# A change to a kernel

A Trainium2 kernel in raw Bass. Each change is traced through the code before it is run; then its result is given, and at the end why.

## The inputs

The reference program's inputs, by name, type and shape:

~~~text
x: float32 [8, 1024, 256]
adj: float32 [8, 1024, 1024]
L0_gnn_W: float32 [256, 512]
L1_gnn_Wv: float32 [256, 256]
L1_gnn_bv: float32 [256]
L1_gnn_aw: float32 [512, 1]
L1_gnn_ab: float32 [1]
L1_gnn_Wk: float32 [3, 256, 256]
L1_gnn_bk: float32 [3, 256]
L2_gnn_W1: float32 [256, 256]
L2_gnn_b1: float32 [256]
L2_gnn_W2: float32 [256, 256]
L2_gnn_b2: float32 [256]
L2_gnn_W3: float32 [256, 256]
L2_gnn_b3: float32 [256]
L3_gnn_Wq: float32 [256, 256]
L3_gnn_bq: float32 [256]
L3_gnn_Wk: float32 [256, 256]
L3_gnn_bk: float32 [256]
L3_gnn_Wv: float32 [256, 256]
L3_gnn_bv: float32 [256]
L3_gnn_Wo: float32 [256, 256]
L3_gnn_bo: float32 [256]
~~~

## The kernel

This version passes the check below. Parts that the changes do not touch are left out, as marked.

~~~python
from contextlib import ExitStack
import concourse.bass as bass
from concourse import mybir
F32 = mybir.dt.float32
F32R = mybir.dt.float32r
ALU = mybir.AluOpType
ACT = mybir.ActivationFunctionType
AX = mybir.AxisListType
P = 128
def build_program(nc: bass.Bass, d: dict, out: bass.AP):
    B, N, F = d["x"].shape
    NT = N // P
    FT = F // P
    HALVES = N // 512
    TPH = NT // HALVES
    H = 8
    HD = F // H
    G = P // HD
    UNITS = NT * H
    EPS_DEG, EPS_ROW, EPS_LN = 1e-6, 1e-12, 1e-5
    SLOPE = 0.2
    LAG = 2
    QSCALE = 2.0 * HD ** -0.5
    STACK = 3 * HD
    COPIES = 2 * G * HALVES
    W_L0X, W_L0G, W_K0, W_K1, W_K2, W_G1, W_G2, W_G3, W_Q, W_K, W_V, W_O = range(12)
    BLOCKS = NT // 2
    PAIRS = NT // 2
# ... lines 29 to 33 left out
    TP_ORDER = TP_L0 + TP_L1 + sum([x_units(layer, half) for layer in (2, 3) for half in range(HALVES)], [])
    tp = {unit: n for n, unit in enumerate(TP_ORDER)}
    TP_UNITS = len(TP_ORDER)
    def banks_of(n, unit):
        if n < len(TP_L0):
            return ((4, 5, 2, 3)[n % 4],)
        if unit[0] == "al":
            return ((6, 7), (4, 5))[unit[1] % 2]
        return (4 + n % 2,)
    BANKS = [banks_of(n, unit) for n, unit in enumerate(TP_ORDER)]
    FREED = [max([m + 1 for m in range(n) if set(BANKS[m]) & set(BANKS[n])], default=0) for n in range(TP_UNITS)]
    QK = [(1, 0, 0), (1, 1, 0), (0, 0, 0), (1, 0, 1), (1, 1, 1), (0, 1, 0), (0, 0, 1), (0, 1, 1)]
    PR_ORDER = ([("g", k) for k in range(PAIRS)] + [("layer 0", t) for t in range(NT)] +
# ... lines 47 to 50 left out
    pr = {unit: n for n, unit in enumerate(PR_ORDER)}
    PR_UNITS = len(PR_ORDER)
# ... lines 53 to 55 left out
    x3_d = nc.dram_tensor("x3_spill", [NT, P, F], F32, kind="Internal").ap()
    t_d = nc.dram_tensor("t_spill", [2, NT, P, N], F32, kind="Internal").ap()
    with ExitStack() as ctx:
        def sb(name, shape, dt=F32, stack=ctx):
            return stack.enter_context(nc.sbuf_tensor(name, shape, dt))
        def sem(name):
            return ctx.enter_context(nc.semaphore(name))
# ... lines 63 to 79 left out
        xn = sb("xn", [P, NT, F])
# ... lines 81 to 108 left out
            st_bb = sb("st_bb", [P, 2, FT, P], F32, s)
            st_bk = sb("st_bk", [3, F], F32, s)
            st_row = sb("st_row", [1, 2, F], F32, s)
            st_ab = sb("st_ab", [1, 2], F32, s)
        ctx.enter_context(nc.sbuf_tensor("t_area", [P, 2 * NT * N], F32))
        with ExitStack() as s:
            xt_hi = sb("xt_hi", [P, FT, N], F32R, s)
            xt_lo = sb("xt_lo", [P, FT, N], F32R, s)
            u_hi = sb("u_hi", [P, NT * F], F32R, s)
            u_lo = sb("u_lo", [P, NT * F], F32R, s)
        RSLOTS, P0SLOTS, P1SLOTS = 3, 7, 8
        with ExitStack() as s:
            pt_0 = sb("pt_0", [P, P0SLOTS, TPH, P], F32, s)
            pt_1 = sb("pt_1", [P, P1SLOTS - 2, TPH, P], F32, s)
            c_f = sb("c_f", [P, 2, P], F32, s)
            c_hi = sb("c_hi", [P, 2, P], F32R, s)
            c_lo = sb("c_lo", [P, 2, P], F32R, s)
            rbc = sb("rbc", [P, 2, P], F32, s)
            xr = sb("xr", [P, 2, F], F32, s)
        ctx.enter_context(nc.sbuf_tensor("u_area", [P, 4 * NT * F], F32))
        with ExitStack() as s:
            r = sb("r", [P, RSLOTS, N], F32, s)
            pt_2 = sb("pt_2", [P, 2, TPH, P], F32, s)
        with ExitStack() as s:
            al_area = sb("al_area", [P, 4, N], F32, s)
        with ExitStack() as s:
            sj_row = sb("sj_row", [P, N], F32, s)
            ev = sb("ev", [P, 2, N], F32, s)
        with ExitStack() as s:
            qk0_hi = sb("qk0_hi", [P, 2, N], F32R, s)
            qk0_lo = sb("qk0_lo", [P, 2, N], F32R, s)
        with ExitStack() as s:
            y = sb("y", [P, 4, F], F32, s)
        ctx.enter_context(nc.sbuf_tensor("r_area", [P, 4 * N], F32))
        ps = ctx.enter_context(nc.psum_tensor("ps", [P, 8, 512], F32))
        ACC, TP, PR = 0, 4, 6
        uh = u_hi[:, :].rearrange("p (t f) -> p t f", f=F)
        ul = u_lo[:, :].rearrange("p (t f) -> p t f", f=F)
        f32 = lambda ap: ap.bitcast(F32)
        al = lambda t: al_area[:, 1 + t % 3, :]
        def p_half(u, half):
            if half == 0:
                return pt_0[:, u % P0SLOTS, :, :]
            k = u % P1SLOTS
            return pt_1[:, k, :, :] if k < P1SLOTS - 2 else pt_2[:, k - (P1SLOTS - 2), :, :]
        set_in = sem("set_in")
        set_const = sem("set_const")
        set_pe = sem("set_pe")
        set_act = sem("set_act")
        set_dve = sem("set_dve")
        adj_in = [sem(f"adj_in{t}") for t in range(NT)]
        x_in = [sem(f"x_in{h}") for h in range(2)]
        passed = sem("passed")
        drained = sem("drained")
        t_out = sem("t_out")
        t_in = [sem(f"t_in{k}") for k in range(BLOCKS)]
        tp_full = sem("tp_full")
        tp_hi = sem("tp_hi")
# ... lines 167 to 173 left out
        pr_free = sem("pr_free")
# ... lines 175 to 196 left out
        ln_done = sem("ln_done")
# ... lines 198 to 208 left out
        p_act = sem("p_act")
        p_dve = sem("p_dve")
        ctx_half = sem("ctx_half")
        ctx_done = sem("ctx_done")
# ... lines 213 to 215 left out
        c_raw = sem("c_raw")
# ... lines 217 to 221 left out
        def tp_bank(n):
            return ps[:, BANKS[n][0], :]
        def nth(b, per, n):
            return b * per + n
        def qk_place(part, staged, kept):
            ft, m, half = part
            return (staged[:, m * N + half * 512:m * N + (half + 1) * 512] if ft == 1 else
                    kept[:, m, half * 512:(half + 1) * 512])
        def copies_place(n):
            h, m, half = n // 4, n // 2 % 2, n % 2
            return (q_stack, k_stack)[m][0:STACK, h, half * 512:(half + 1) * 512]
        def tp_x(layer, half):
            return tp["x", layer, half, 0]
        def tp_a(layer, j):
            return tp["adj", j, 0]
        def al_pair(t):
            first = BANKS[tp["al", t]][0]
            return ps[:, first:first + 2, :].rearrange("p h (j i) -> p (h j) i", i=P)
        AF_L0, AF_P2, AF_C1, AF_C2, AF_C3, AF_PER = 0, NT, 2 * NT, 2 * NT + 4, 2 * NT + 8, 3 * NT + 8
        U_G, U_V, U_Z, U_C, U_PER = 0, 4, 4 + PAIRS, 4 + 2 * PAIRS, 4 + 5 * PAIRS
        LN_PER = 4 * NT
        block = ctx.enter_context(nc.Block())
        @block.sync
        def _(sp):
# ... lines 246 to 264 left out
            for h in range(2):
                sp.dma_start(xn[:, TPH * h:TPH * (h + 1), :], x_d[0, :, TPH * h:TPH * (h + 1), :]).then_inc(x_in[h], 16)
            for t in range(NT):
                sp.dma_start(adjn[:, t, :], adj_d[0, t]).then_inc(adj_in[t], 16)
            def element(b, last):
# ... lines 270 to 274 left out
                for k in range(BLOCKS):
                    at = slice(2 * k * P, 2 * (k + 1) * P)
                    sp.wait_ge(acc_full, nth(b, AF_PER, AF_P2 + 2 * k + 2))
                    for n, kept in enumerate((t_hi, t_lo)):
                        sp.dma_start(f32(kept[:, :, at]), t_d[n, :, :, at].rearrange("j p n -> p j n")).then_inc(t_in[k], 16)
                for t in range(NT):
                    sp.wait_ge(ln_done, nth(b, LN_PER, 2 * NT + t + 1))
                    sp.dma_start(x3_d[t], xn[:, t, :]).then_inc(spilled, 16)
                for g in range(G):
                    rows = slice(HD * g, HD * (g + 1))
                    for n in range(2):
                        if g == 0:
                            sp.wait_ge(pr_free, nth(b, PR_UNITS, pr["qk", (1, n, 1)] + 1))
                        at = slice(n * N, (n + 1) * N)
                        hi, lo = f32(u_hi[rows, at]), f32(u_lo[rows, at])
                        stack = q_stack if n == 0 else k_stack
                        for part, src in enumerate((hi, hi, lo) if n == 0 else (lo, hi, hi)):
                            sp.dma_start(f32(stack[HD * part:HD * (part + 1), G + g, :]), src).then_inc(stacked[g], 16)
                for g in range(G):
                    sp.wait_ge(stacked[g], nth(b, 16 * 6, 16 * 6))
                for t in range(NT):
                    if t == 0:
                        sp.wait_ge(spilled, nth(b, 16 * NT, 16 * NT))
                    if t >= 2:
                        store(b, t - 2)
                        sp.wait_ge(out_done[t % 2], nth(b, 8 * NT, 16 * (t // 2)))
                    sp.dma_start(xr[:, t % 2, :], x3_d[t]).then_inc(xr_in[t % 2], 16)
                    if not last:
                        sp.wait_ge(masked, nth(b, UNITS, H * (t + 1)))
                        sp.dma_start(adjn[:, t, :], adj_d[b + 1, t]).then_inc(adj_in[t], 16)
                if not last:
                    sp.wait_ge(ctx_done, nth(b, 2 * NT, 2 * NT))
                    for h in range(2):
                        sp.dma_start(xn[:, TPH * h:TPH * (h + 1), :],
                                     x_d[b + 1, :, TPH * h:TPH * (h + 1), :]).then_inc(x_in[h], 16)
                store(b, NT - 2)
                store(b, NT - 1)
# ... lines 312 to 314 left out
            def store(b, t):
                sp.wait_ge(ln_done, nth(b, LN_PER, 3 * NT + t + 1))
                sp.dma_start(out_d[b, t], xr[:, t % 2, :]).then_inc(out_done[t % 2], 16)
# ... lines 318 to 320 left out
        SET_LOADS = 16 * (1 + 1 + 3 + 5 + 2 + 2 + 4 + 4)
        @block.gpsimd
        def _(pool):
# ... lines 324 to 331 left out
            def layer_norm(b, layer):
                for t in range(NT):
                    norm_tile(b, layer, t)
            def norm_tile(b, layer, t):
                k = t % 4
                pool.wait_ge(stat_ready, nth(b, LN_PER, layer * NT + t + 1))
                pool.tensor_tensor(vare[:, k:k + 1], mv[:, k, 1:2], eps_ln[:, :], ALU.add).then_inc(var_ready, 1)
                pool.tensor_tensor(nmean[:, k:k + 1], zero[:, :], mv[:, k, 0:1], ALU.subtract).then_inc(neg_mean, 1)
                pool.wait_ge(var_ready, nth(b, LN_PER, layer * NT + t + 1))
                pool.tensor_tensor(rstd[:, k:k + 1], vare[:, k:k + 1], expo[:, 0:1], ALU.pow).then_inc(rstd_ready, 1)
                pool.wait_ge(neg_mean, nth(b, LN_PER, layer * NT + t + 1))
                pool.wait_ge(rstd_ready, nth(b, LN_PER, layer * NT + t + 1))
                pool.tensor_tensor(shift[:, k:k + 1], nmean[:, k:k + 1], rstd[:, k:k + 1],
                                   ALU.mult).then_inc(shift_ready, 1)
            for b in range(B):
# ... lines 347 to 349 left out
                for u in range(UNITS + 13):
# ... lines 351 to 360 left out
                    if u < UNITS:
                        pool.wait_ge(masked, nth(b, UNITS, u + 1))
                        if u >= 4:
                            pool.wait_ge(exp_done, nth(b, UNITS, u - 3))
# ... lines 365 to 367 left out
        def _(pe):
            def three(dst, a_hi, a_lo, b_hi, b_lo, first, last, check=False):
                pe.matmul(dst, a_hi, b_hi, start=first, stop=False, skip_group_check=check)
                pe.matmul(dst, a_hi, b_lo, start=False, stop=False, skip_group_check=check)
                return pe.matmul(dst, a_lo, b_hi, start=False, stop=last, skip_group_check=check)
# ... lines 373 to 403 left out
            def tp_wait(b, n):
                if FREED[n]:
                    pe.wait_ge(tp_free, nth(b, TP_UNITS, FREED[n]))
# ... lines 407 to 419 left out
            def transpose_adj(b, layer, j):
                for half in range(HALVES):
                    n = tp_a(layer, j) + half
                    tp_wait(b, n)
                    for t in range(TPH):
                        i = TPH * half + t
                        if layer == 0 and j == 0:
                            pe.wait_ge(adj_in[i], nth(b, 16, 16))
                        last = pe.transpose(tp_bank(n)[:, t * P:(t + 1) * P],
                                            adjn[:, i, j * P:(j + 1) * P], ident)
                    last.then_inc(tp_full, 1)
            def transpose_alpha(b, t):
                pe.wait_ge(al_ready, nth(b, NT, t + 1))
                if t == 0:
                    pe.wait_ge(pr_free, nth(b, PR_UNITS, pr["si", 1] + 1))
                tp_wait(b, tp["al", t])
                for j in range(NT):
                    last = pe.transpose(al_pair(t)[:, j, :], al(t)[:, j * P:(j + 1) * P], ident)
                last.then_inc(tp_full, 1)
            def project(dst, w, rows, a_hi=xt_hi, a_lo=xt_lo):
                for ft in range(FT):
                    last = three(dst, a_hi[:, ft, rows * P:(rows + 1) * P], a_lo[:, ft, rows * P:(rows + 1) * P],
                                 w_hi[:, w, ft, :], w_lo[:, w, ft, :], ft == 0, ft == FT - 1)
                return last
            def pr_bank(b, n):
                if n >= 2 and PR_ORDER[n - 2][0] == "z":
                    pe.wait_ge(pr_act, nth(b, NT + PAIRS, NT + PR_ORDER[n - 2][1] + 1))
                elif n >= 2 and PR_ORDER[n - 2][0] == "layer 0":
                    pe.wait_ge(pr_act, nth(b, NT + PAIRS, PR_ORDER[n - 2][1] + 1))
                elif n >= 2:
                    pe.wait_ge(pr_free, nth(b, PR_UNITS, n - 1))
                return ps[:, PR + n % 2, :]
            def project_pairs(b, name, w, rows_ready, pairs=range(PAIRS)):
                for k in pairs:
                    pe.wait_ge(*rows_ready(k))
                    dst = pr_bank(b, pr[name, k])
                    for s in range(2):
                        last = project(dst[:, s * F:(s + 1) * F], w, 2 * k + s)
                    last.then_inc(pr_full, 1)
            def rows_wait(b, name, j):
                if j % 2 == 0:
                    if name == "z":
                        pe.wait_ge(u_ready, nth(b, PAIRS, j // 2 + 1))
                    else:
                        pe.wait_ge(pr_free, nth(b, PR_UNITS, pr[name, j // 2] + 1))
            def transposed_product(dst, ft, j, half, first, last):
                return three(dst, uh[:, j, ft * P:(ft + 1) * P], ul[:, j, ft * P:(ft + 1) * P],
                             t_hi[:, j, half * 512:(half + 1) * 512], t_lo[:, j, half * 512:(half + 1) * 512],
                             first, last)
            def repeated(w, ft):
                return w[:, ft, 0:1].broadcast_to([P, P])
            def si_columns(b, half):
                dst = pr_bank(b, pr["si", half])
                for t in range(TPH):
                    rows = slice((TPH * half + t) * P, (TPH * half + t + 1) * P)
                    for ft in range(FT):
                        for part in (xt_hi, xt_lo):
                            last = pe.matmul(dst[:, 2 * t:2 * t + 2], part[:, ft, rows], wsi_pair[:, ft, :],
                                             start=(ft == 0 and part is xt_hi), stop=(ft == FT - 1 and part is xt_lo))
                last.then_inc(pr_full, 1)
            def xt_wait(b, layer):
                return lambda k: (tp_free, nth(b, TP_UNITS, tp_x(layer, k // (PAIRS // 2)) + 2))
            def row_product(b, t, af):
                name, k = {AF_L0: ("g", 0), AF_P2: ("z", NT), AF_C3: ("conv 2", 2 * NT)}[af]
                if t >= 4:
                    pe.wait_ge(acc_free, nth(b, 3 * NT, k + t - 3))
                for j in range(NT):
                    if t == 0:
                        rows_wait(b, name, j)
                    if t == 0 and af == AF_L0:
                        pe.wait_ge(tp_free, nth(b, TP_UNITS, tp_a(0, j) + 2))
                    last = three(ps[:, ACC + t % 4, 0:F], t_hi[:, j, t * P:(t + 1) * P], t_lo[:, j, t * P:(t + 1) * P],
                                 uh[:, j, :], ul[:, j, :], j == 0, j == NT - 1)
                last.then_inc(acc_full, 1)
            def stack_copies(b, n):
                h, m, half = n // 4, n // 2 % 2, n % 2
                if n >= 4:
                    pe.wait_ge(copies_dve if n % 2 else copies_act, nth(b, COPIES // 2, n // 2 - 1))
                at = slice(half * 512, (half + 1) * 512)
                block = lambda k, count: placer[:, (4 * h + k) * HD:(4 * h + k + count) * HD]
                dst = ps[0:STACK, ACC + n % 4, :]
                if m == 0:
                    pe.matmul(dst, block(2, 3), qk0_hi[:, 0, at], start=True, stop=False)
                    last = pe.matmul(dst, block(0, 3), qk0_lo[:, 0, at], start=False, stop=True)
                else:
                    pe.matmul(dst, block(1, 3), qk0_hi[:, 1, at], start=True, stop=False)
                    last = pe.matmul(dst, block(3, 3), qk0_lo[:, 1, at], start=False, stop=True)
                last.then_inc(copies_full, 1)
            def scores(b, u):
                qt, h = divmod(u, H)
                if u == 0:
                    pe.wait_ge(copies_act, nth(b, COPIES // 2, COPIES // 2))
                    pe.wait_ge(copies_dve, nth(b, COPIES // 2, COPIES // 2))
                if G <= u < 2 * G:
                    pe.wait_ge(stacked[u - G], nth(b, 16 * 6, 16 * 6))
                if u >= 2:
                    pe.wait_ge(masked, nth(b, UNITS, u - 1))
                for half in range(HALVES):
                    last = pe.matmul(ps[:, 2 * (u % 2) + half, :], q_stack[0:STACK, h, qt * P:(qt + 1) * P],
                                     k_stack[0:STACK, h, half * 512:(half + 1) * 512], start=True, stop=True)
                last.then_inc(s_full, 1)
            def transpose_p(b, u):
                pe.wait_ge(exp_done, nth(b, UNITS, u + 1))
                for half in range(HALVES):
                    if u >= 1:
                        pe.wait_ge(p_dve if half == 0 else p_act, nth(b, UNITS, u))
                    for t in range(TPH):
                        last = pe.transpose(ps[:, TP + half, t * P:(t + 1) * P],
                                            r[:, u % RSLOTS, (TPH * half + t) * P:(TPH * half + t + 1) * P], ident)
                    last.then_inc(p_full, 1)
            def context(b, grp, kts):
                qt, g = divmod(grp, 2)
                for kt in kts:
                    if kt == 0:
                        pe.wait_ge(p_dve, nth(b, UNITS, G * grp + G))
                        if grp == 0:
                            pe.wait_ge(pr_free, nth(b, PR_UNITS, PR_UNITS))
                        elif g == 0:
                            pe.wait_ge(c_raw, nth(b, NT, qt))
                    if kt == TPH:
                        pe.wait_ge(p_act, nth(b, UNITS, G * grp + G))
                    for hh in range(G):
                        h = g * G + hh
                        last = pe.matmul(ps[HD * hh:HD * (hh + 1), 6, g * P:(g + 1) * P],
                                         xn[:, kt, h * HD:(h + 1) * HD], p_half(grp * G + hh, kt // TPH)[:, kt % TPH, :],
                                         start=(kt == 0), stop=(kt == NT - 1), tile_position=(0, HD * hh))
                    if kt == TPH - 1:
                        last.then_inc(ctx_half, 1)
                    if kt == NT - 1:
                        last.then_inc(ctx_done, 1)
            def spread_denominators(b, qt):
                pe.wait_ge(rp_ready, nth(b, NT, qt + 1))
                if qt >= 1:
                    pe.wait_ge(h_sum, nth(b, NT, qt))
                for g in range(2):
                    for hh in range(G):
                        h = g * G + hh
                        last = pe.matmul(ps[HD * hh:HD * (hh + 1), 7, g * P:(g + 1) * P],
                                         rprow[:, qt % 2, h:h + 1].broadcast_to([P, HD]), ident[:, :],
                                         start=True, stop=True, tile_position=(0, HD * hh))
                last.then_inc(rbc_full, 1)
            def output(b, qt):
                pe.wait_ge(c_ready, nth(b, NT, qt + 1))
                for g in range(2):
                    last = three(ps[:, 7, 0:F], c_hi[:, g, :], c_lo[:, g, :], w_hi[:, W_O, g, :], w_lo[:, W_O, g, :],
                                 g == 0, g == 1)
                last.then_inc(o_full, 1)
            pe.wait_ge(set_act, 12)
            for b in range(B):
# ... lines 569 to 573 left out
                pe.wait_ge(drained, b + 1)
                project_pairs(b, "g", W_L0G, xt_wait(b, 0), range(2))
                transpose_x_half(b, 0, 1)
                transpose_adj(b, 0, 4)
                transpose_adj(b, 0, 5)
                project_pairs(b, "g", W_L0G, xt_wait(b, 0), range(2, PAIRS))
                transpose_adj(b, 0, 6)
                transpose_adj(b, 0, 7)
                self_part = lambda t: project(pr_bank(b, pr["layer 0", t])[:, 0:F], W_L0X, t).then_inc(pr_full, 1)
                self_part(0)
                self_part(1)
# ... lines 585 to 590 left out
                for half in range(HALVES):
# ... lines 592 to 600 left out
                    if half == 0:
                        si_columns(b, 0)
                        project_pairs(b, "v", W_K2, xt_wait(b, 1), range(2))
                project_pairs(b, "v", W_K2, xt_wait(b, 1), range(2, PAIRS))
                si_columns(b, 1)
                transpose_alpha(b, 0)
                for t in range(NT):
                    if t + 1 < NT:
                        transpose_alpha(b, t + 1)
                    else:
                        project_pairs(b, "z", W_K1, xt_wait(b, 1), range(2))
                    pe.wait_ge(tp_free, nth(b, TP_UNITS, tp["al", t] + 1))
                    dst = ps[:, ACC + t // 2, (t % 2) * F:(t % 2 + 1) * F]
# ... lines 614 to 618 left out
                last.then_inc(hop_full, 1)
                project_pairs(b, "z", W_K1, xt_wait(b, 1), range(2, PAIRS))
                for t in range(NT):
                    project(pr_bank(b, pr["h", t])[:, 0:F], W_K0, t).then_inc(pr_full, 1)
                    row_product(b, t, AF_P2)
                    if t == NT - 3:
                        transpose_x_half(b, 2, 0)
                project_pairs(b, "conv 0", W_G1, xt_wait(b, 2), range(2))
                transpose_x_half(b, 2, 1)
                project_pairs(b, "conv 0", W_G1, xt_wait(b, 2), range(2, PAIRS))
                pe.wait_ge(acc_free, nth(b, 3 * NT, 2 * NT))
                for half in range(HALVES):
                    for k in range(BLOCKS // 2 * half, BLOCKS // 2 * (half + 1)):
                        pe.wait_ge(t_in[k], nth(b, 32, 32))
                    for ft in range(FT):
# ... lines 634 to 637 left out
                        last.then_inc(acc_full, 1)
                h_wait = lambda c: (lambda k: (h_ready, nth(b, 8, 4 * c + (2 if k < NT // 4 else 4))))
                project_pairs(b, "conv 1", W_G2, h_wait(0))
                for half in range(HALVES):
                    for ft in range(FT):
# ... lines 643 to 646 left out
                        last.then_inc(acc_full, 1)
                project_pairs(b, "conv 2", W_G3, h_wait(1))
                for t in range(NT):
                    row_product(b, t, AF_C3)
                    if t == NT - 3:
                        transpose_x_half(b, 3, 0)
                for n, (ft, m, half) in enumerate(QK):
                    if n == 3:
                        transpose_x_half(b, 3, 1)
                    pe.wait_ge(tp_free, nth(b, TP_UNITS, tp_x(3, half) + 2))
                    dst = pr_bank(b, pr["qk", (ft, m, half)])
                    cols_h, w = slice(half * 512, (half + 1) * 512), (W_Q, W_K)[m]
                    for et in range(FT):
                        last = three(dst, w_hi[:, w, et, ft * P:(ft + 1) * P], w_lo[:, w, et, ft * P:(ft + 1) * P],
                                     xt_hi[:, et, cols_h], xt_lo[:, et, cols_h], et == 0, et == FT - 1)
                    last.then_inc(pr_full, 1)
                pe.wait_ge(pr_free, nth(b, PR_UNITS, pr["qk", QK[-1]] + 1))
                for n in range(COPIES):
                    stack_copies(b, n)
                scores(b, 0)
                PIECES = {7: (0, range(0, 3)), 8: (0, range(3, 6)), 9: (0, range(6, 8)),
                          10: (1, range(0, 2)), 11: (1, range(2, 4)), 12: (1, range(4, 6)), 13: (1, range(6, 8))}
                for s in range(UNITS + 10):
                    if s + 1 < UNITS and s < LAG:
                        scores(b, s + 1)
                        project_pairs(b, "values", W_V, xt_wait(b, 3), range(2 * s, 2 * s + 2))
                    if LAG <= s < UNITS + LAG:
                        transpose_p(b, s - LAG)
                    if s + 1 < UNITS and s >= LAG:
                        scores(b, s + 1)
                    for at, (g, kts) in PIECES.items():
                        if s >= at and (s - at) % H == 0 and (s - at) // H < NT:
                            context(b, 2 * ((s - at) // H) + g, kts)
                    if s >= 11 and (s - 11) % H == 0 and (s - 11) // H < NT:
                        spread_denominators(b, (s - 11) // H)
                    if s >= 16 and (s - 16) % H == 0 and (s - 16) // H < NT:
                        output(b, (s - 16) // H)
        @block.scalar
        def _(act):
            copy = lambda dst, src, scale=1.0: nc.scalar.activation(dst, src, ACT.Copy, scale=scale)
            act.wait_ge(set_in, SET_LOADS)
            act.wait_ge(set_const, 6)
            for n, slot in enumerate((W_L0X, W_L0G, W_Q, W_K, W_V, W_O)):
                act.wait_ge(set_pe, n + 1)
                copy(w_hi[:, slot, :, :].rearrange("p k o -> p (k o)"), ps[:, TP + n % 2, :],
                     QSCALE if slot == W_Q else 1.0).then_inc(set_act, 1)
            copy(w_hi[:, W_K0:W_G3 + 1, :, :].rearrange("p w k o -> p (w k o)"),
                 st_nat[:, :, :, :].rearrange("p w k o -> p (w k o)")).then_inc(set_act, 1)
# ... lines 695 to 717 left out
            def x_transposed(b, layer, half):
                for ft in range(FT):
                    n = tp_x(layer, half) + ft
                    act.wait_ge(tp_full, nth(b, TP_UNITS, n + 1))
                    copy(xt_hi[:, ft, half * 512:(half + 1) * 512], tp_bank(n)).then_inc(tp_hi, 1)
            def adj_transposed(b, layer, j):
                for half in range(HALVES):
                    n = tp_a(layer, j) + half
                    act.wait_ge(tp_full, nth(b, TP_UNITS, n + 1))
                    copy(t_hi[:, j, half * 512:(half + 1) * 512], tp_bank(n)).then_inc(tp_hi, 1)
            def rows_from_pr(b, name, pairs=range(PAIRS)):
                for k in pairs:
                    n = pr[name, k]
                    act.wait_ge(pr_full, nth(b, PR_UNITS, n + 1))
                    copy(u_hi[:, k * 512:(k + 1) * 512], ps[:, PR + n % 2, :]).then_inc(u_act, 1)
            def hidden(b, c, af):
                for k in range(2 * FT):
                    n, half, ft = 4 * c + k, k // FT, k % FT
                    act.wait_ge(acc_full, nth(b, AF_PER, af(k)))
                    if n >= 2:
                        act.wait_ge(h_ready, nth(b, 8, n - 1))
                    act.activation(ev[:, n % 2, 0:512], ps[:, ACC + k, :], ACT.Relu,
                                   bias=cols[:, c, ft:ft + 1]).then_inc(h_raw, 1)
                    act.wait_ge(h_raw, nth(b, 8, n + 1))
                    copy(xt_hi[:, ft, half * 512:(half + 1) * 512], ev[:, n % 2, 0:512]).then_inc(h_hi, 1)
            def normalise(b, layer, t):
                act.wait_ge(shift_ready, nth(b, LN_PER, layer * NT + t + 1))
                src, dst = (y[:, t % 4, :], xn[:, t, :]) if layer < 3 else (xr[:, t % 2, :], xr[:, t % 2, :])
                act.activation(dst, src, ACT.Identity, bias=shift[:, t % 4:t % 4 + 1],
                               scale=rstd[:, t % 4:t % 4 + 1]).then_inc(ln_done, 1)
            for b in range(B):
# ... lines 749 to 776 left out
                def scaled(t):
                    if t == TPH:
                        act.wait_ge(si_ready, nth(b, 2, 2))
                    act.activation(al(t), sj_row[:, :], ACT.Identity, bias=si_scaled[:, t:t + 1],
                                   scale=SLOPE).then_inc(e_scaled, 1)
                def exponential(t):
                    act.wait_ge(e_lin, nth(b, NT, t + 1))
                    act.activation(al(t), al(t), ACT.Exp).then_inc(e_exp, 1)
# ... lines 785 to 799 left out
                for k in range(NT // 2 + 1):
                    if k < NT // 2:
                        n = pr["z", k]
                        act.wait_ge(pr_full, nth(b, PR_UNITS, n + 1))
                        if k >= 2:
                            act.wait_ge(pr_free, nth(b, PR_UNITS, pr["z", k - 2] + 1))
                        copy(ev[:, k % 2, 0:512], ps[:, PR + n % 2, :]).then_inc(pr_act, 1)
                    if k >= 1:
                        act.wait_ge(pr_free, nth(b, PR_UNITS, pr["z", k - 1] + 1))
                        copy(u_hi[:, (k - 1) * 512:k * 512], ev[:, (k - 1) % 2, 512:1024]).then_inc(u_act, 1)
                for t in range(NT - 3):
# ... lines 811 to 828 left out
                for k, part in enumerate(QK):
# ... lines 830 to 834 left out
                    n = pr["qk", part]
                    act.wait_ge(pr_full, nth(b, PR_UNITS, n + 1))
                    act.activation(qk_place(part, u_hi, qk0_hi), ps[:, PR + n % 2, :], ACT.Identity,
                                   bias=cols[:, 2 + m, ft:ft + 1]).then_inc(qk_hi, 1)
# ... lines 839 to 841 left out
                for s in range(UNITS + 14):
                    if s >= 21 and (s - 21) % H == 0 and (s - 21) // H < NT:
                        normalise(b, 3, (s - 21) // H)
                    if LAG <= s < UNITS + LAG:
                        u = s - LAG
                        if u == 0:
                            for g in range(G):
                                act.wait_ge(stacked[g], nth(b, 16 * 6, 16 * 6))
                        act.wait_ge(p_full, nth(b, 2 * UNITS, 2 * u + 2))
                        if u >= P1SLOTS:
                            act.wait_ge(ctx_done, nth(b, 2 * NT, (u - P1SLOTS) // G + 1))
                        copy(p_half(u, 1).rearrange("p t q -> p (t q)"), ps[:, TP + 1, :]).then_inc(p_act, 1)
                    if s < UNITS:
                        qt, h = divmod(s, H)
                        act.wait_ge(neg_max, nth(b, UNITS, s + 1))
                        if h == 0 and qt >= 2:
                            act.wait_ge(rp_ready, nth(b, NT, qt - 1))
                        act.activation(r[:, s % RSLOTS, :], r[:, s % RSLOTS, :], ACT.Exp, bias=nmax[:, s % 4:s % 4 + 1],
                                       accum_out=prow[:, qt % 2, h:h + 1]).then_inc(exp_done, 1)
                    if s >= 12 and (s - 12) % H == 0 and (s - 12) // H < NT:
                        qt = (s - 12) // H
                        act.wait_ge(rbc_full, nth(b, NT, qt + 1))
                        if qt >= 1:
                            act.wait_ge(c_raw, nth(b, NT, qt))
                        copy(rbc[:, :, :].rearrange("p g q -> p (g q)"), ps[:, 7, 0:2 * P]).then_inc(rbc_ready, 1)
                    if s >= 14 and (s - 14) % H == 0 and (s - 14) // H < NT:
                        qt = (s - 14) // H
                        act.wait_ge(c_raw, nth(b, NT, qt + 1))
                        if qt >= 1:
                            act.wait_ge(o_full, nth(b, NT, qt))
                        copy(c_hi[:, :, :], c_f[:, :, :]).then_inc(c_hi_ready, 1)
        @block.vector
        def _(dve):
# ... lines 875 to 897 left out
            def alone():
                dve.sem_inc(passed, 1)
            def rest(dst, value, hi, done):
                dve.tensor_tensor(dst, value, f32(hi), ALU.subtract).then_inc(done, 1)
            def x_transposed(b, layer, half):
                for ft in range(FT):
                    n = tp_x(layer, half) + ft
                    at = slice(half * 512, (half + 1) * 512)
                    dve.wait_ge(tp_hi, nth(b, TP_UNITS, n + 1))
                    dve.tensor_tensor(xt_lo[:, ft, at], tp_bank(n), f32(xt_hi[:, ft, at]),
                                      ALU.subtract).then_inc(tp_free, 1)
            def adj_transposed(b, layer, j):
                for half in range(HALVES):
                    n = tp_a(layer, j) + half
                    at = slice(half * 512, (half + 1) * 512)
                    dve.wait_ge(tp_hi, nth(b, TP_UNITS, n + 1))
                    dve.tensor_tensor(t_lo[:, j, at], tp_bank(n), f32(t_hi[:, j, at]),
                                      ALU.subtract).then_inc(tp_free, 1)
            def rows_from_pr(b, name, u0, pairs=range(PAIRS)):
                for k in pairs:
                    n = pr[name, k]
                    at = slice(k * 512, (k + 1) * 512)
                    dve.wait_ge(u_act, nth(b, U_PER, u0 + k + 1))
                    dve.tensor_tensor(u_lo[:, at], ps[:, PR + n % 2, :], f32(u_hi[:, at]),
                                      ALU.subtract).then_inc(pr_free, 1)
            def tile_stats(b, layer, t):
                raw_stats(b, layer, t)
                mean_variance(b, layer, t)
            def raw_stats(b, layer, t):
                src = y[:, t % 4, :] if layer < 3 else xr[:, t % 2, :]
                if layer < 3:
                    dve.wait_ge(y_ready, nth(b, 3 * NT, layer * NT + t + 1))
                else:
                    dve.wait_ge(h_sum, nth(b, NT, t + 1))
                dve.bn_stats(stats[:, t % 4, :], src).then_inc(bn_raw, 1)
            def mean_variance(b, layer, t):
                dve.wait_ge(bn_raw, nth(b, LN_PER, layer * NT + t + 1))
                alone()
                dve.bn_aggr(mv[:, t % 4, :], stats[:, t % 4, :]).then_inc(stat_ready, 1)
            def y_free(b, layer, t):
                if t >= 4:
                    dve.wait_ge(ln_done, nth(b, LN_PER, layer * NT + t - 3))
            def relu_residual(b, layer, t):
                y_free(b, layer, t)
                dve.scalar_tensor_tensor(out=y[:, t % 4, :], in0=ev[:, t % 2, F:2 * F], scalar=0.0, in1=xn[:, t, :],
                                         op0=ALU.max, op1=ALU.add).then_inc(y_ready, 1)
            def si_half(b, half):
                n, rows = pr["si", half], slice(TPH * half, TPH * (half + 1))
                dve.wait_ge(pr_full, nth(b, PR_UNITS, n + 1))
                dve.tensor_reduce(si_col[:, rows], ps[:, PR + n % 2, 0:2 * TPH].rearrange("p (t k) -> p t k", k=2),
                                  AX.X, ALU.add).then_inc(pr_free, 1)
                dve.wait_ge(pr_free, nth(b, PR_UNITS, n + 1))
                dve.tensor_scalar(si_scaled[:, rows], si_col[:, rows], SLOPE, None, ALU.mult).then_inc(si_ready, 1)
            def hidden(b, c):
                for k in range(2 * FT):
                    n, half, ft = 4 * c + k, k // FT, k % FT
                    at = slice(half * 512, (half + 1) * 512)
                    dve.wait_ge(h_hi, nth(b, 8, n + 1))
                    rest(xt_lo[:, ft, at], ev[:, n % 2, 0:512], xt_hi[:, ft, at], h_ready)
            for b in range(B):
# ... lines 958 to 1000 left out
                def linear(t):
                    dve.wait_ge(e_scaled, nth(b, NT, t + 1))
                    dve.scalar_tensor_tensor(out=al(t), in0=sj_row[:, :], scalar=si_col[:, t:t + 1], in1=al(t),
                                             op0=ALU.add, op1=ALU.max).then_inc(e_lin, 1)
                def weights(t):
                    dve.wait_ge(e_exp, nth(b, NT, t + 1))
                    alone()
                    dve.tensor_tensor_reduce(out=al(t), in0=al(t), in1=adjn[:, t, :], scale=1.0, scalar=0.0, op0=ALU.mult,
                                             op1=ALU.add, accum_out=rsum[:, t:t + 1]).then_inc(al_ready, 1)
# ... lines 1010 to 1030 left out
                for k in range(NT // 2 + 1):
                    if k < NT // 2:
# ... lines 1033 to 1035 left out
                        for s in range(2):
                            t = 2 * k + s
                            last = dve.scalar_tensor_tensor(
                                out=ev[:, k % 2, 512 + s * F:512 + (s + 1) * F],
                                in0=ps[:, ACC + k, s * F:(s + 1) * F], scalar=rdeg[:, t:t + 1],
                                in1=ev[:, k % 2, s * F:(s + 1) * F], op0=ALU.mult, op1=ALU.add)
                        last.then_inc(pr_free, 1)
                    if k >= 1:
                        at = slice((k - 1) * 512, k * 512)
                        dve.wait_ge(u_act, nth(b, U_PER, U_Z + k))
                        rest(u_lo[:, at], ev[:, (k - 1) % 2, 512:1024], u_hi[:, at], u_ready)
                for t in range(NT + 1):
                    if t < NT:
                        n = pr["h", t]
                        dve.wait_ge(pr_full, nth(b, PR_UNITS, n + 1))
                        dve.tensor_tensor(ev[:, t % 2, 0:F], ps[:, PR + n % 2, 0:F], bias_k[:, :],
                                          ALU.add).then_inc(pr_free, 1)
                        dve.wait_ge(pr_free, nth(b, PR_UNITS, n + 1))
                        dve.wait_ge(acc_full, nth(b, AF_PER, AF_P2 + t + 1))
                        dve.scalar_tensor_tensor(out=ev[:, t % 2, F:2 * F], in0=ps[:, ACC + t % 4, 0:F],
# ... lines 1056 to 1069 left out
                for t in range(NT + 1):
                    if t < NT:
# ... lines 1072 to 1075 left out
                        y_free(b, 2, t)
                        dve.tensor_tensor(y[:, t % 4, :], ev[:, t % 2, 0:F], xn[:, t, :], ALU.add).then_inc(y_ready, 1)
                        tile_stats(b, 2, t)
                    if t == NT - 3:
                        x_transposed(b, 3, 0)
                for k, part in enumerate(QK):
# ... lines 1082 to 1086 left out
                    dve.scalar_tensor_tensor(out=qk_place(part, u_lo, qk0_lo), in0=ps[:, PR + n % 2, :],
                                             scalar=cols[:, 2 + m, ft:ft + 1], in1=f32(qk_place(part, u_hi, qk0_hi)),
                                             op0=ALU.add, op1=ALU.subtract).then_inc(pr_free, 1)
                for n in range(1, COPIES, 2):
                    dve.wait_ge(copies_full, nth(b, COPIES, n + 1))
                    dve.tensor_copy(copies_place(n), ps[0:STACK, ACC + n % 4, :]).then_inc(copies_dve, 1)
                for s in range(UNITS + 13):
                    if s < UNITS:
                        qt, h = divmod(s, H)
                        dve.wait_ge(s_full, nth(b, UNITS, s + 1))
                        if s >= RSLOTS:
                            dve.wait_ge(p_full, nth(b, 2 * UNITS, 2 * (s - RSLOTS) + 2))
                        if s >= 4:
                            dve.wait_ge(neg_max, nth(b, UNITS, s - 3))
                        alone()
                        dve.tensor_tensor_reduce(
                            out=r[:, s % RSLOTS, :], in0=ps[:, 2 * (s % 2):2 * (s % 2) + 2, :].rearrange("p a c -> p (a c)"),
                            in1=adjn[:, qt, :], scale=1.0, scalar=-3.0e38, op0=ALU.mult, op1=ALU.max,
                            accum_out=mmax[:, s % 4:s % 4 + 1]).then_inc(masked, 1)
                    for k in range(2 * s, 2 * s + 2) if s < LAG else ():
                        n = pr["values", k]
                        if k == 0:
                            dve.wait_ge(spilled, nth(b, 16 * NT, 16 * NT))
                        dve.wait_ge(pr_full, nth(b, PR_UNITS, n + 1))
                        dve.tensor_copy(xn[:, 2 * k:2 * k + 2, :].rearrange("p t f -> p (t f)"),
                                        ps[:, PR + n % 2, :]).then_inc(pr_free, 1)
                    if LAG <= s < UNITS + LAG:
                        u = s - LAG
                        if u == 0:
                            for g in range(G):
                                dve.wait_ge(stacked[g], nth(b, 16 * 6, 16 * 6))
                        dve.wait_ge(p_full, nth(b, 2 * UNITS, 2 * u + 1))
                        if u >= P0SLOTS:
                            dve.wait_ge(ctx_half, nth(b, 2 * NT, (u - P0SLOTS) // G + 1))
                        dve.tensor_copy(p_half(u, 0).rearrange("p t q -> p (t q)"), ps[:, TP, :]).then_inc(p_dve, 1)
                    if s >= 8 and (s - 8) % H == 0 and (s - 8) // H < NT:
                        qt = (s - 8) // H
                        dve.wait_ge(exp_done, nth(b, UNITS, H * (qt + 1)))
                        if qt >= 2:
                            dve.wait_ge(rbc_full, nth(b, NT, qt - 1))
                        dve.reciprocal(rprow[:, qt % 2, :], prow[:, qt % 2, :]).then_inc(rp_ready, 1)
                    if s >= 14 and (s - 14) % H == 0 and (s - 14) // H < NT:
                        qt = (s - 14) // H
                        dve.wait_ge(rbc_ready, nth(b, NT, qt + 1))
                        dve.wait_ge(ctx_done, nth(b, 2 * NT, 2 * qt + 2))
                        dve.tensor_tensor(c_f[:, :, :].rearrange("p g q -> p (g q)"), ps[:, 6, 0:2 * P],
                                          rbc[:, :, :].rearrange("p g q -> p (g q)"), ALU.mult).then_inc(c_raw, 1)
                    if s == H * (NT - 1) + 15:
                        dve.wait_ge(c_hi_ready, nth(b, NT, NT))
# ... lines 1136 to 1147 left out
def kernel(**inputs):
# ... lines 1149 to 1154 left out
    for name, value in inputs.items():
        a = np.ascontiguousarray(value)
        arrays[f"in_{name}"] = a
        drams[name] = nc.dram_tensor(f"in_{name}", a.shape, mybir.dt.from_np(a.dtype), kind="ExternalInput").ap()
    shape = arrays["in_x"].shape
    out = nc.dram_tensor("out", shape, F32, kind="ExternalOutput").ap()
# ... lines 1161 to 1164 left out
~~~

## The check

Each version is built for the chip and then run in the instruction-level simulator with its race detector on. The run must end, and the outputs must be finite and agree with the reference within bounds. A version can fail by a data race, a semaphore race, a deadlock, NaN or inf, wrong values, a read of memory that it has not written, or a refusal by the build. The simulator fills memory that was never written with NaN and refuses most reads of bytes that still belong to an earlier tile.

## Change 1, to the kernel above

~~~diff
--- before.py
+++ after.py
@@ -118,13 +118,13 @@
             u_lo = sb("u_lo", [P, NT * F], F32R, s)
         RSLOTS, P0SLOTS, P1SLOTS = 3, 7, 8
         with ExitStack() as s:
-            pt_0 = sb("pt_0", [P, P0SLOTS, TPH, P], F32, s)
-            pt_1 = sb("pt_1", [P, P1SLOTS - 2, TPH, P], F32, s)
             c_f = sb("c_f", [P, 2, P], F32, s)
             c_hi = sb("c_hi", [P, 2, P], F32R, s)
             c_lo = sb("c_lo", [P, 2, P], F32R, s)
             rbc = sb("rbc", [P, 2, P], F32, s)
             xr = sb("xr", [P, 2, F], F32, s)
+            pt_0 = sb("pt_0", [P, P0SLOTS, TPH, P], F32, s)
+            pt_1 = sb("pt_1", [P, P1SLOTS - 2, TPH, P], F32, s)
         ctx.enter_context(nc.sbuf_tensor("u_area", [P, 4 * NT * F], F32))
         with ExitStack() as s:
             r = sb("r", [P, RSLOTS, N], F32, s)
@@ -148,7 +148,7 @@
         al = lambda t: al_area[:, 1 + t % 3, :]
         def p_half(u, half):
             if half == 0:
-                return pt_0[:, u % P0SLOTS, :, :]
+                return pt_0[:, (u + P0SLOTS - 2) % P0SLOTS, :, :]
             k = u % P1SLOTS
             return pt_1[:, k, :, :] if k < P1SLOTS - 2 else pt_2[:, k - (P1SLOTS - 2), :, :]
         set_in = sem("set_in")
@@ -295,6 +295,7 @@
                 for t in range(NT):
                     if t == 0:
                         sp.wait_ge(spilled, nth(b, 16 * NT, 16 * NT))
+                        sp.wait_ge(pr_free, nth(b, PR_UNITS, PR_UNITS))
                     if t >= 2:
                         store(b, t - 2)
                         sp.wait_ge(out_done[t % 2], nth(b, 8 * NT, 16 * (t // 2)))
@@ -527,26 +528,23 @@
                         last = pe.transpose(ps[:, TP + half, t * P:(t + 1) * P],
                                             r[:, u % RSLOTS, (TPH * half + t) * P:(TPH * half + t + 1) * P], ident)
                     last.then_inc(p_full, 1)
-            def context(b, grp, kts):
+            def context(b, grp, part):
                 qt, g = divmod(grp, 2)
-                for kt in kts:
-                    if kt == 0:
-                        pe.wait_ge(p_dve, nth(b, UNITS, G * grp + G))
-                        if grp == 0:
-                            pe.wait_ge(pr_free, nth(b, PR_UNITS, PR_UNITS))
-                        elif g == 0:
-                            pe.wait_ge(c_raw, nth(b, NT, qt))
-                    if kt == TPH:
-                        pe.wait_ge(p_act, nth(b, UNITS, G * grp + G))
+                if part == 0:
+                    pe.wait_ge(p_dve, nth(b, UNITS, G * grp + G))
+                    if grp == 0:
+                        pe.wait_ge(pr_free, nth(b, PR_UNITS, PR_UNITS))
+                    elif g == 0:
+                        pe.wait_ge(c_raw, nth(b, NT, qt))
+                else:
+                    pe.wait_ge(p_act, nth(b, UNITS, G * grp + G))
+                for kt in range(TPH * part, TPH * (part + 1)):
                     for hh in range(G):
                         h = g * G + hh
                         last = pe.matmul(ps[HD * hh:HD * (hh + 1), 6, g * P:(g + 1) * P],
                                          xn[:, kt, h * HD:(h + 1) * HD], p_half(grp * G + hh, kt // TPH)[:, kt % TPH, :],
                                          start=(kt == 0), stop=(kt == NT - 1), tile_position=(0, HD * hh))
-                    if kt == TPH - 1:
-                        last.then_inc(ctx_half, 1)
-                    if kt == NT - 1:
-                        last.then_inc(ctx_done, 1)
+                last.then_inc(ctx_done if part else ctx_half, 1)
             def spread_denominators(b, qt):
                 pe.wait_ge(rp_ready, nth(b, NT, qt + 1))
                 if qt >= 1:
@@ -664,21 +662,19 @@
                 for n in range(COPIES):
                     stack_copies(b, n)
                 scores(b, 0)
-                PIECES = {7: (0, range(0, 3)), 8: (0, range(3, 6)), 9: (0, range(6, 8)),
-                          10: (1, range(0, 2)), 11: (1, range(2, 4)), 12: (1, range(4, 6)), 13: (1, range(6, 8))}
                 for s in range(UNITS + 10):
-                    if s + 1 < UNITS and s < LAG:
+                    if s + 1 < UNITS:
                         scores(b, s + 1)
-                        project_pairs(b, "values", W_V, xt_wait(b, 3), range(2 * s, 2 * s + 2))
+                    if s < PAIRS:
+                        project_pairs(b, "values", W_V, xt_wait(b, 3), range(s, s + 1))
                     if LAG <= s < UNITS + LAG:
                         transpose_p(b, s - LAG)
-                    if s + 1 < UNITS and s >= LAG:
-                        scores(b, s + 1)
-                    for at, (g, kts) in PIECES.items():
-                        if s >= at and (s - at) % H == 0 and (s - at) // H < NT:
-                            context(b, 2 * ((s - at) // H) + g, kts)
-                    if s >= 11 and (s - 11) % H == 0 and (s - 11) // H < NT:
-                        spread_denominators(b, (s - 11) // H)
+                    for part in range(2):
+                        grp, late = divmod(s - 7 - 2 * part, G)
+                        if late == 0 and 0 <= grp < 2 * NT:
+                            context(b, grp, part)
+                    if s >= 12 and (s - 12) % H == 0 and (s - 12) // H < NT:
+                        spread_denominators(b, (s - 12) // H)
                     if s >= 16 and (s - 16) % H == 0 and (s - 16) // H < NT:
                         output(b, (s - 16) // H)
         @block.scalar
@@ -858,8 +854,8 @@
                             act.wait_ge(rp_ready, nth(b, NT, qt - 1))
                         act.activation(r[:, s % RSLOTS, :], r[:, s % RSLOTS, :], ACT.Exp, bias=nmax[:, s % 4:s % 4 + 1],
                                        accum_out=prow[:, qt % 2, h:h + 1]).then_inc(exp_done, 1)
-                    if s >= 12 and (s - 12) % H == 0 and (s - 12) // H < NT:
-                        qt = (s - 12) // H
+                    if s >= 13 and (s - 13) % H == 0 and (s - 13) // H < NT:
+                        qt = (s - 13) // H
                         act.wait_ge(rbc_full, nth(b, NT, qt + 1))
                         if qt >= 1:
                             act.wait_ge(c_raw, nth(b, NT, qt))
@@ -1103,12 +1099,12 @@
                             out=r[:, s % RSLOTS, :], in0=ps[:, 2 * (s % 2):2 * (s % 2) + 2, :].rearrange("p a c -> p (a c)"),
                             in1=adjn[:, qt, :], scale=1.0, scalar=-3.0e38, op0=ALU.mult, op1=ALU.max,
                             accum_out=mmax[:, s % 4:s % 4 + 1]).then_inc(masked, 1)
-                    for k in range(2 * s, 2 * s + 2) if s < LAG else ():
-                        n = pr["values", k]
-                        if k == 0:
+                    if s < PAIRS:
+                        n = pr["values", s]
+                        if s == 0:
                             dve.wait_ge(spilled, nth(b, 16 * NT, 16 * NT))
                         dve.wait_ge(pr_full, nth(b, PR_UNITS, n + 1))
-                        dve.tensor_copy(xn[:, 2 * k:2 * k + 2, :].rearrange("p t f -> p (t f)"),
+                        dve.tensor_copy(xn[:, 2 * s:2 * s + 2, :].rearrange("p t f -> p (t f)"),
                                         ps[:, PR + n % 2, :]).then_inc(pr_free, 1)
                     if LAG <= s < UNITS + LAG:
                         u = s - LAG
~~~

### Trace

**Step 1. Hunks.** Shapes used: N=1024, F=256, so NT=8, HALVES=2, TPH=4, HD=32, G=4, UNITS=64, PAIRS=4.
- Layout: `pt_0` and `pt_1` move behind `c_f`, `c_hi`, `c_lo`, `rbc`, `xr` in `u_area`.
- `p_half`: half 0 uses slot `(u + 5) % 7`.
- sync: a wait on `pr_free` before the first `xr` load.
- `context`: takes `part` (four kts) instead of a range; same `ctx_half` and `ctx_done` increments.
- PE loop: scores first, one "values" pair per trip for s<4, context halves at 7+4·grp and 9+4·grp, spread from s=12 (was 11).
- scalar: `rbc` copy at s=13 (was 12).
- vector: one "values" pair per trip for s<4.

**Step 2. Bytes of the area.** Both views start where `u_area` starts. First view: `xt_hi` 0–8192, `xt_lo` 8192–16384, `u_hi` 16384–24576, `u_lo` 24576–32768.
Old second view: `pt_0` 0–14336, `pt_1` 14336–26624, then `c_f`, `c_hi`, `c_lo`, `rbc` of 1024 each, and `xr` 30720–32768.
New: `c_f` 0–1024, `c_hi` –2048, `c_lo` –3072, `rbc` –4096, `xr` 4096–6144, `pt_0` 6144–20480, `pt_1` 20480–32768. The total is still 32768 bytes, which fits `u_area` exactly.
So `xr` leaves the tail of `u_lo` and lands on `xt_hi[:, 1, 0:512]`, exactly 4096–6144.

**Step 3. Do the late "values" products still read xt under new writers?** The projections read `xt_hi` and `xt_lo` at PE s=0..3. DVE copies u=0 at s=2 to slot 5 (16384–18432) and u=1 at s=3 to slot 6 (18432–20480), both in `u_hi`. Its u=2 copy at s=4 goes to slot 0 (6144–8192), in `xt_hi`. By then DVE has passed `dve.wait_ge(pr_full, ... n + 1)` for pair 3 at s=3, so PE has finished with xt. ScalarE's half-1 writes lie in `u_hi`, `u_lo` and `pt_2`. The stack DMAs read `u_hi` and `u_lo`; both engines wait for all `stacked[g]` at u=0. The rotation is what makes this safe.

**Step 4. Can the first xr load overwrite xt too early?** `sp.wait_ge(pr_free, nth(b, PR_UNITS, PR_UNITS))` stands before t=0's load. The last `pr_free` comes from DVE after its wait on pair 3's `pr_full`. The load is therefore behind PE's last read. The wait can be met: the stack DMAs precede it on the queue, and DVE s=0..3 needs only `spilled` and score units 0..3. Nothing sync issues later is needed.

**Step 5. Slot reuse.** Units u and u-7 share a half-0 slot; u=7 waits `ctx_half` 1, which PE gives at s=7 after transposing u=5. u=11 waits 2, given at PE s=11. PE needs `p_dve` 12 only for u=12 at s=14. Half 1: u=8 waits `ctx_done` 1 from PE s=9, before the transpose of u=9 at s=11. Last trip: group 15's parts run at s=67 and 69, inside UNITS+10=74. No cycle appears.

**Step 6. Scores before transposes.** At PE s, `scores(s + 1)` waits `masked` s, i.e. unit s-1. That unit needs the transpose of unit s-4, issued at PE s-2. For s=3: unit 2 needs no `p_full` (RSLOTS=3). The values banks: pair 2 at s=2 needs pair 0 freed, which DVE does at s=0. This closes.

**Step 7. Banks 6 and 7.** Context group 0 at s=7 waits for all `pr_free`. Group 0 closes at s=9 before group 1 opens at s=11, so accumulations in bank 6 do not overlap. Group 2 at s=15 waits `c_raw` 1; DVE gives it at s=14 after `rbc_ready` (ScalarE s=13, from PE's spread at s=12) and `ctx_done` 2 (PE s=13). Spread for qt=1 at s=20 follows `h_sum` 1. Bank 7 stays ordered through `rbc_ready`, `c_raw`, `c_ready`.

**Step 8. What does the next batch write over the moved buffers?** For b+1, ScalarE's `x_transposed(b+1, 0, 0)` writes `xt_hi[:, 0, 0:512]` (0–2048) and `xt_hi[:, 1, 0:512]` (4096–6144).
For `c_f`, `c_hi`, `c_lo`, `rbc`: the last users feed `c_ready`, PE's final `output` waits for that, and the next batch's PE transposes follow on PE; matmuls complete in program order by the Trainium skill's TensorE page. ScalarE then waits `tp_full`. These buffers are ordered.
`pt_0` is read by PE, so the same chain covers it.

**Step 9. Is xr also ordered?** Its last reader is the DMA in `store`: `sp.dma_start(out_d[b, t], xr[:, t % 2, :]).then_inc(out_done[t % 2], 16)`, for t=6 and 7. For t=7 it starts after `ln_done`, which ScalarE raises in `normalise(b, 3, 7)` at s=77, the end of its loop. ScalarE's next work is batch b+1.
To write xt it must pass `act.wait_ge(tp_full, ...)`. The x loads feeding that transpose are issued after `ctx_done` and before `store(b, NT - 2)` and `store(b, NT - 1)`, so `x_in` says nothing about those stores. PE's queue ends with `output` at s=72, which does not wait for `ln_done` or `out_done`. Transposes of b+1 can therefore run before tiles 6 and 7 are stored.

**Step 10. Does `drained` close it?** `pe.wait_ge(drained, b + 1)` stands before `project_pairs(b, "g", ..., range(2))`. That projection waits `xt_wait` for k=0, i.e. `tp_free` for x half 0; only `transpose_x_half(b, 0, 1)` follows it, so half 0 is transposed ahead of `drained`. In the old layout `xr` lay at 30720–32768, pair 3 of `u_lo`, first written after a "g" projection. The new place is written one phase earlier, ahead of `drained`. Who increments `drained`, and lines 569–573 and 749–776, are left out, as are `transpose_x_half` and the start of `element`. The diff alters none of them.

**Step 11. Follow the access.** Sync issues the t=7 store after `ln_done` and reads 5120–6144. ScalarE, once past that `normalise`, copies `tp_bank(n)` for ft=1 over 4096–6144. The DMA's read and the ScalarE write have no printed semaphore between them; the Trainium skill says a DMA is finished only when its full semaphore count arrives. The printed element loop loads `x_d[b + 1]`, so more than one batch is expected; with one batch this overlap would not exist.

**Step 12. Weighing.** The in-batch rotation, the new `pr_free` wait and the retimed pieces all close. The cross-batch hazard stays open: `xr` was moved under a buffer refilled early in the next batch. It is an unordered DMA read against a ScalarE write, which a race detector should report whether or not the values change. A data race is forecast; the remaining doubt is an unseen ScalarE or PE wait.

Verdict before the run: it fails with a data race (chance of passing: 14 in 100).

### Result

The version failed with a data race.

~~~text
RaceCondition: Single-core race (core 0)
WRITE(xt_hi) without proper synchronization with prior op READ(xr) that updates out_done0 to 64, but this WRITE only waited on out_done0 >= 48. The prior op is SDMA packets on HWDGE queue of SP (qSPDynamicHW) engines 0,1,2,3,4,5,6,7,8,9,10,11,12,13,14,15 (#112 on engine 0).
Prior Instruction I-216 :  SP DMACopy wait:S[ln_done]>=31 out=[dt.float32@out_set+196608:[[256, 128], [1, 256]]] in=[dt.float32@xr_set:[[512, 128], [1, 256]]] queue=qSPDynamicHW mode=Copy oob_is_err=True cce_op=AluOpType.bypass single_packet=False ant_dge_precooked=True  update:S[out_done0]+=16
Current Instruction I-33895 : ACT Activation wait:S[tp_full]>=46 out=[dt.float32r@xt_hi_set+1024:[[2048, 128], [1, 512]]] in=[dt.float32@ps_set+2560:[[4096, 128], [1, 512]], 0, 1, 0] func=ActivationFunctionType.Copy  update:S[tp_hi]++1
~~~

## Why change 1 failed

Another version passed the same check. Against the failing version:

~~~diff
--- before.py
+++ after.py
@@ -122,9 +122,9 @@
             c_hi = sb("c_hi", [P, 2, P], F32R, s)
             c_lo = sb("c_lo", [P, 2, P], F32R, s)
             rbc = sb("rbc", [P, 2, P], F32, s)
+            pt_1 = sb("pt_1", [P, P1SLOTS - 2, TPH, P], F32, s)
+            pt_0 = sb("pt_0", [P, P0SLOTS, TPH, P], F32, s)
             xr = sb("xr", [P, 2, F], F32, s)
-            pt_0 = sb("pt_0", [P, P0SLOTS, TPH, P], F32, s)
-            pt_1 = sb("pt_1", [P, P1SLOTS - 2, TPH, P], F32, s)
         ctx.enter_context(nc.sbuf_tensor("u_area", [P, 4 * NT * F], F32))
         with ExitStack() as s:
             r = sb("r", [P, RSLOTS, N], F32, s)
@@ -148,8 +148,8 @@
         al = lambda t: al_area[:, 1 + t % 3, :]
         def p_half(u, half):
             if half == 0:
-                return pt_0[:, (u + P0SLOTS - 2) % P0SLOTS, :, :]
-            k = u % P1SLOTS
+                return pt_0[:, u % P0SLOTS, :, :]
+            k = (u + P1SLOTS - 2) % P1SLOTS
             return pt_1[:, k, :, :] if k < P1SLOTS - 2 else pt_2[:, k - (P1SLOTS - 2), :, :]
         set_in = sem("set_in")
         set_const = sem("set_const")
@@ -295,7 +295,6 @@
                 for t in range(NT):
                     if t == 0:
                         sp.wait_ge(spilled, nth(b, 16 * NT, 16 * NT))
-                        sp.wait_ge(pr_free, nth(b, PR_UNITS, PR_UNITS))
                     if t >= 2:
                         store(b, t - 2)
                         sp.wait_ge(out_done[t % 2], nth(b, 8 * NT, 16 * (t // 2)))
~~~

The first hunk of change 1 puts `xr` after 4096 bytes of small tiles, at 4096–6144 of `u_area`. With F=256 and N=1024 that is exactly `xt_hi[:, 1, 0:512]`.

The read in the message is the `out_d` store of tile 6: 196608 is 6·32768 elements, `ln_done` 31 is 3·8+6+1, and its completion raises `out_done0` to 64. The write starts at element 1024 of `xt_hi`, byte 4096: next batch's ft=1, half-0 copy. Its wait on `tp_full` reaches back only to `out_done0` 48, most likely through the wait `16 * (t // 2)` before the tile-6 load. The x loads behind that transpose are issued before `store(b, NT - 2)`.

In the passing kernel `xr` lay at 30720–32768, pair 3 of `u_lo`. That pair is first rewritten from a "g" projection issued after `pe.wait_ge(drained, b + 1)`; who raises `drained` is not printed.

Hunk 1 of the repair puts `xr` back there: 4096 + 12288 + 14336 = 30720. This cures the race.

The deciding rule is from the Trainium skill's DMA page: only the full completion count shows that a DMA has finished. On a chip the late store could read new `xt_hi` bytes; how often is not run.

The trace in hindsight. The cause was reached: steps 2, 9 and 10 decided it, by the bytes 4096–6144, by x loads issued ahead of the last stores, and by a write that comes ahead of the "g" projections.

Step 4 is false in "DVE s=0..3 needs only `spilled` and score units 0..3". Before pair 3, DVE also waits for `stacked[g]` at 96 and `p_full` 1 in trip 2, and for `p_full` 2 in trip 3. The stack DMAs are issued earlier on sync, so no cycle follows.

Step 11 follows tile 7; the message names tile 6, in the other slot.

That half 0 is transposed ahead of `drained` follows from the printed lines: the first "g" projection stands directly behind that wait and needs half 0's `tp_free`, so the left-out transposes must come before it. The result settles the doubt about an unseen wait, and that a second batch runs.

To carry over. When a buffer is moved inside overlaid SBUF, recompute which older view it now covers and find that view's first write in the next batch. Then check that the guard for the buffer's last DMA read stands before that write.
